# A change to a kernel

A Trainium2 kernel in raw Bass. Each change is traced through the code before it is run; then its result is given, and at the end why.

## The kernel

This version passes the check below. Parts that the changes do not touch are left out, as marked.

~~~python
import concourse.bass as bass
from concourse import mybir
from concourse.alu_op_type import AluOpType as ALU
from contextlib import ExitStack
F32 = mybir.dt.float32
BF16 = mybir.dt.bfloat16
I32 = mybir.dt.int32
ACT = mybir.ActivationFunctionType
AX = mybir.AxisListType
P = 128
LAP = 6
BIG = 1.0e38
# ... lines 13 to 16 left out
class Step:
    def __init__(self, t, lap, slot, rows):
        self.t, self.lap, self.slot, self.rows = t, lap, slot, rows
    def ring(self, depth):
        return self.slot % depth
    def div(self, depth):
        return self.lap * (LAP // depth) + self.slot // depth
    def after(self, depth):
        return not isinstance(self.t, int) or self.t >= depth
    def shift(self, by):
        over = (self.slot + by) // LAP
        return Step(self.t + by, self.lap + over, (self.slot + by) % LAP, P)
def ring_uses(tiles, depth, slot):
    return (tiles - slot + depth - 1) // depth
def walk(eng, full, unroll, tail_rows, body):
    for t in range(unroll):
        body(Step(t, 0, t, P))
    with eng.Fori(1, full // unroll) as lap:
        for k in range(unroll):
# ... lines 36 to 42 stand in the diff
    FULL, TAIL = N // P, N % P
    NT = FULL + 1
    C = D // P
    ET = 80
    EG = 4
    GROUPS = ET // EG
    PAD_NODE = ET * P - 1
# ... lines 50 to 55 stand in the diff
    POOL_SET = 10
    NG = 3
    LAPS_E = ET // (2 * EG)
    E_FULL, E_TAIL = src.shape[0] // P, src.shape[0] % P
    node_rows = nc.dram_tensor("node_rows", (N, WIDE), F32).ap()
    node_table = nc.dram_tensor("node_table", (N, TAB), F32).ap()
# ... lines 62 to 64 left out
    ctx = ExitStack()
    with ctx:
        def sb(name, shape, dt=F32):
            return ctx.enter_context(nc.sbuf_tensor(name, shape, dt))
        def sem(name):
            return ctx.enter_context(nc.semaphore(name))
        ident = sb("ident", [P, P])
# ... lines 72 to 74 left out
        wn = sb("wn", [P, D])
        table = sb("table", [P, NT + 1, TAB])
        logits = sb("logits", [P, NT, S])
        src_i = sb("src_i", [P, ET], I32)
        dst_i = sb("dst_i", [P, ET], I32)
        dst_f = sb("dst_f", [P, ET])
        hi_f = sb("hi_f", [P, ET])
        lo_f = sb("lo_f", [P, ET])
        iota_f = sb("iota_f", [P, P])
        flag_t = sb("flag_t", [P, ET])
        pos_i = sb("pos_i", [P, ET], I32)
        first_end = sb("first_end", [ET, 1], I32)
        chain = sb("chain", [ET, ET])
# ... lines 88 to 93 stand in the diff
        e_src = scratch("e_src", [ET, P], I32)
        e_dst = scratch("e_dst", [ET, P], I32)
        e_srcf = scratch("e_srcf", [ET, P])
        e_dstf = scratch("e_dstf", [ET, P])
        e_flag = scratch("e_flag", [ET, P])
        e_eq = scratch("e_eq", [ET, P])
# ... lines 100 to 121 left out
        ph = ExitStack()
# ... lines 123 to 161 left out
        ph = ExitStack()
# ... lines 163 to 172 left out
        uT = scratch("uT", [P, D])
# ... lines 174 to 180 left out
        mrun = scratch("mrun", [S, 2, 1])
        nneg = scratch("nneg", [S, 1])
        gmax = scratch("gmax", [S, 1])
        cc = scratch("cc", [P, 1])
        dT = scratch("dT", [S, NG * P])
        dsum = scratch("dsum", [S, 1])
# ... lines 187 to 208 stand in the diff
            return ps[:, b * 512 + at:b * 512 + at + n]
        def sems(names):
            return [sem(n) for n in names.split()]
        s_in, s_edge_in, s_edge_pad, s_dstp, s_ident, s_pool = sems("s_in s_edge_in s_edge_pad s_dstp s_ident s_pool")
        s_dve, s_pe, s_gp = sems("s_dve s_pe s_gp")
        s_copies, s_sq, s_slots = sems("s_copies s_sq s_slots")
        xa_in = [sem(f"xa_in_{i}") for i in range(6)]
        a_bn, a_mv, a_ve, a_rstd, a_hh, a_mr, a_tr, a_ev, a_att, a_row, a_tab, a_out = sems(
            "a_bn a_mv a_ve a_rstd a_hh a_mr a_tr a_ev a_att a_row a_tab a_out")
        a_st = [sem(f"a_st_{i}") for i in range(NU)]
        e_row = [sem(f"e_row_{i}") for i in range(2)]
        e_tab = [sem(f"e_tab_{i}") for i in range(2)]
        e_x = [sem(f"e_x_{i}") for i in range(XR)]
        e_out = [sem(f"e_out_{i}") for i in range(4)]
        e_ix, e_sc, e_lk, e_fb, e_dsc, e_tr, e_flag_ev, e_pm, e_sm, e_dif = sems(
            "e_ix e_sc e_lk e_fb e_dsc e_tr e_flag_ev e_pm e_sm e_dif")
        e_exp, e_back, e_em, e_hot, e_hist, e_deg, e_init = sems(
            "e_exp e_back e_em e_hot e_hist e_deg e_init")
        e_vv, e_same, e_mm, e_rl, e_z, e_lcp, e_mcp, e_go = sems("e_vv e_same e_mm e_rl e_z e_lcp e_mcp e_go")
        b_in, b_ff, b_fix, b_dve, b_pe, b_act = sems("b_in b_ff b_fix b_dve b_pe b_act")
        n_x = [sem(f"n_x_{i}") for i in range(3)]
        n_ag = [sem(f"n_ag_{i}") for i in range(3)]
        n_st = [sem(f"n_st_{i}") for i in range(3)]
        n_ix, n_mr, n_hh, n_t1, n_ev1, n_mm, n_sum, n_x1, n_bn, n_mv, n_u, n_sq = sems(
            "n_ix n_mr n_hh n_t1 n_ev1 n_mm n_sum n_x1 n_bn n_mv n_u n_sq")
        n_t3, n_ev3, n_lg, n_pw, n_gam, n_tok, n_L, n_keep, n_go = sems(
# ... lines 235 to 249 stand in the diff
                n[0] += 1
                ins.then_inc(s, 1)
                eng.wait_ge(s, n[0])
            return link
        block = ctx.enter_context(nc.Block())
        @block.sync
        def _(sp):
            sp.wait_ge(s_edge_pad, 2)
            for buf, lst in ((e_src, src), (e_dst, dst)):
                sp.dma_start(buf[0:E_FULL, :], lst[0:E_FULL * P].rearrange("(k p) -> k p", p=P)).then_inc(s_edge_in, 16)
                sp.dma_start(buf[E_FULL:E_FULL + 1, 0:E_TAIL],
                             lst[E_FULL * P:].rearrange("(a p) -> a p", a=1)).then_inc(s_edge_in, 16)
            sp.dma_start(wfc2[:, 0:DH], w_fc[:, :]).then_inc(s_in, 16)
            sp.dma_start(wfc2[:, DH:2 * DH], w_fc[:, :]).then_inc(s_in, 16)
            sp.dma_start(attn_sb[:, :], attn[:, :]).then_inc(s_in, 16)
            for half in range(2):
                rows = slice(half * DH, (half + 1) * DH)
                sp.dma_start(wfcT[rows, :], w_cat[DH:2 * DH, :]).then_inc(s_in, 16)
            sp.wait_ge(s_edge_pad, 3)
            for half in range(2):
                rows = slice(half * DH, (half + 1) * DH)
                sp.dma_start(wres[rows, rows], w_cat[0:DH, :]).then_inc(s_in, 16)
            sp.dma_start(slots_sb[:, :], slots[:, :]).then_inc(s_in, 16)
            sp.dma_start(scale_sb[:, :], scale.rearrange("(s a) -> s a", a=1)).then_inc(s_in, 16)
            sp.dma_start(wn[:, :], norm_w.partition_broadcast(P)).then_inc(s_in, 16)
            sp.wait_ge(s_edge_in, 64)
            sp.dma_start(dst_padded[:, :], e_dst[:, :]).then_inc(s_dstp, 16)
            def load_x(st):
                if st.after(6):
                    sp.wait_ge(a_hh, st.t - 5)
                sp.dma_start(xa[0:st.rows, st.slot, :], x[tile_rows(st), :]).then_inc(xa_in[st.slot], 16)
            def store_row(st):
                sp.wait_ge(a_row, st.t + 1)
                sp.dma_start(node_rows[tile_rows(st), :], frow[0:st.rows, st.slot, :]).then_inc(a_st[st.slot], 16)
# ... lines 284 to 291 left out
            sp.wait_ge(a_tab, NT)
            for i in range(NU):
                sp.wait_ge(a_st[i], 16 * ring_uses(NT, NU, i))
# ... lines 295 to 298 left out
            def rows_out(lap, k):
# ... lines 300 to 303 left out
                sp.dma_start(seg_rows[bass.ds(t * P, P), :], zo[:, k % 4, :]).then_inc(e_out[k % 4], 16)
# ... lines 305 to 316 left out
            sp.dma_start(rr[:, :], seg_rows.rearrange("(k p) r -> k p r", p=P)[:, P - 1, :]).then_inc(b_in, 16)
            sp.wait_ge(b_fix, 16)
            def store_x1(st):
                sp.wait_ge(n_x1, st.t + 1)
                sp.dma_start(x1_dram[tile_rows(st), :], x1[0:st.rows, st.ring(3), :]).then_inc(n_st[st.ring(3)], 16)
            def nodes_io(st):
# ... lines 323 to 353 stand in the diff
            walk(sp, FULL, NU, TAIL, store_out)
            for i in range(3):
                sp.wait_ge(o_out[i], 16 * ring_uses(NT, 3, i))
        @block.gpsimd
        def _(g):
# ... lines 359 to 361 left out
            g.memset(ident[:, :], 0.0).then_inc(s_ident, 1)
            for i, v in enumerate((-0.5, EPS, 1.0 + EPS, EPS * EPS)):
# ... lines 364 to 379 left out
            def rstd(st):
                b = st.ring(2)
                g.wait_ge(a_mv, st.t + 1)
                g.tensor_tensor(mva[:, b, 2:3], mva[:, b, 1:2], kc[:, 1:2], ALU.add).then_inc(a_ve, 1)
# ... lines 384 to 386 left out
            g.wait_ge(a_tab, NT)
            g.wait_ge(a_out, 16 * (FULL // NU + 1))
            for i in range(NU):
                g.wait_ge(a_st[i], 16 * ring_uses(NT, NU, i))
            def group_rows(lap, gb, first):
                if not first:
# ... lines 393 to 395 left out
                    g.sem_inc(e_go, 1)
                base = lap * XR + gb * EG
                g.tensor_copy(ix_s[:, gb, :], src_i[:, bass.ds(base, EG)]).then_inc(e_ix, 1)
                g.tensor_copy(ix_d[:, gb, :], dst_i[:, bass.ds(base, EG)]).then_inc(e_ix, 1)
# ... lines 400 to 402 left out
                g.sem_inc(e_go, 1)
# ... lines 404 to 408 left out
                for j in range(EG):
                    slot = gb * EG + j
                    if not first:
                        g.wait_ge(e_vv, (lap - 1) * XR + slot + 1)
                        g.sem_inc(e_go, 1)
                    g.indirect_dma_start(
                        out=xg[:, slot, :], out_offset=None, in_=node_rows[:, :],
                        in_offset=bass.IndirectOffsetOnAxis(ap=ix_s[:, gb, j:j + 1], axis=0))\
                        .then_inc(e_x[slot], 16)
# ... lines 418 to 425 left out
            g.indirect_dma_start(out=ff[:, :], out_offset=None, in_=seg_rows[:, :],
                                 in_offset=bass.IndirectOffsetOnAxis(ap=first_end[:, 0:1], axis=0)).then_inc(b_ff, 16)
            g.wait_ge(b_dve, 22)
            g.wait_ge(b_in, 16)
            g.indirect_dma_start(out=seg_rows[:, :], in_=ff[:, :], in_offset=None,
                                 out_offset=bass.IndirectOffsetOnAxis(ap=first_end[:, 0:1], axis=0)).then_inc(b_fix, 16)
            g.wait_ge(b_fix, 16)
            def gather(st, first):
                r, u = st.ring(3), st.t
                if not first:
                    g.wait_ge(n_sum, u - 2)
                    g.wait_ge(n_hh, u - 2)
                    g.wait_ge(n_ag[r], 16 * st.div(3))
                    g.sem_inc(n_go, 1)
                g.tensor_copy(ixn[:, r, :], pos_i[:, bass.ds(u, 1)]).then_inc(n_ix, 1)
                g.tensor_copy(mr[:, r, :], table[:, bass.ds(u, 1), SHIFT:RSTD + 1]).then_inc(n_mr, 1)
                g.memset(agg[:, r, :], 0.0).then_inc(n_ix, 1)
                g.wait_ge(n_ix, u * 2 + 2)
                g.sem_inc(n_go, 1)
                g.indirect_dma_start(out=agg[:, r, :], out_offset=None, in_=seg_rows[:, :],
                                     in_offset=bass.IndirectOffsetOnAxis(ap=ixn[:, r, :], axis=0),
                                     bounds_check=ET * P - 1, oob_is_err=False).then_inc(n_ag[r], 16)
            def norms(st):
# ... lines 449 to 453 left out
                g.tensor_tensor(pw[:, 1:2], pw[:, 0:1], kc[:, 3:4], ALU.add).then_inc(n_pw, 1)
# ... lines 455 to 464 left out
                g.sem_inc(n_go, 1)
# ... lines 466 to 472 left out
            def node_step(st):
                if not (isinstance(st.t, int) and st.t == FULL):
                    gather(st.shift(2), isinstance(st.t, int) and st.t == 0)
                if st.after(1):
                    norms(st.shift(-1))
            g.wait_ge(b_dve, 6)
            gather(Step(0, 0, 0, P), True)
            gather(Step(1, 0, 1, P), True)
            walk(g, FULL, NU, TAIL, node_step)
# ... lines 482 to 487 stand in the diff
                    g.sem_inc(n_go, 1)
                g.dma_start(xo[0:st.rows, st.slot, :], x1_dram[tile_rows(st), :]).then_inc(o_x[st.slot], 16)
            walk(g, FULL, NU, TAIL, load_x1)
        @block.tensor
        def _(pe):
            mm, tr = nc.tensor.matmul, nc.tensor.transpose
            pe.wait_ge(s_in, IN_DMAS)
            mm(bank(6, 2 * H), wfc2[:, :], attn_sb[:, :], start=True, stop=True).then_inc(s_pe, 1)
            pe.wait_ge(s_ident, 2)
            pe.wait_ge(s_dve, 4)
            for i, m in enumerate((e_srcf, e_dstf, e_flag)):
                last = tr(bank(7, ET, i * ET), m[:, :], ident[0:ET, 0:ET])
            last.then_inc(s_pe, 1)
# ... lines 501 to 505 left out
            for c in range(C):
                last = tr(bank(7, S, c * S), slots_sq[:, c * P:(c + 1) * P], ident[0:S, 0:S])
            last.then_inc(s_pe, 1)
            pe.wait_ge(s_dve, 23)
            def attention(st):
# ... lines 511 to 515 left out
                for c in range(C):
                    last = mm(bank(4 + 2 * b + c // 3, FC, c % 3 * FC), haT[:, b, c * P:(c + 1) * P], wfc[:, c, :],
                              start=True, stop=True)
                last.then_inc(a_att, 1)
            def stats_step(st):
# ... lines 521 to 524 left out
                for c in range(C):
                    last = tr(bank(2 * b, P, c * P), ha[:, b, c * P:(c + 1) * P], ident[:, :])
                last.then_inc(a_tr, 1)
# ... lines 528 to 531 left out
            pe.wait_ge(a_tab, NT)
            def group(lap, gb, first):
# ... lines 534 to 539 left out
                pe.sem_inc(e_go, 1)
# ... lines 541 to 546 left out
                for j in range(EG):
                    last = mm(ps[0:ET, 6 * 512:6 * 512 + P], hot_hi[:, gb, j, :], hot_lo[:, gb, j, :],
                              start=(j == 0), stop=(j == EG - 1))
                last.then_inc(e_hist, 1)
# ... lines 551 to 554 left out
                pe.sem_inc(e_go, 1)
                tr(bank(5, EG * H), eeT[:, :], ident[0:EG * H, 0:EG * H])
                tr(bank(5, EG * H, EG * H), smax[:, :], ident[0:EG * H, 0:EG * H]).then_inc(e_back, 1)
# ... lines 558 to 576 left out
            mm(ps[0:ET, 7 * 512:7 * 512 + 1], tri[:, :], cum[:, P - 1:P], start=True, stop=True).then_inc(b_pe, 1)
            pe.wait_ge(b_dve, 5)
            tr(bank(7, ET, 256), pos_f[:, :], ident[0:ET, 0:ET]).then_inc(b_pe, 1)
            pe.wait_ge(b_dve, 7)
            HH = H // 2
            for i in range(2):
                last = mm(ps[0:ET, i * 512:i * 512 + HH * ET], ones[0:ET, 0:ET],
                          bd[:, i * HH:(i + 1) * HH, :].rearrange("j h k -> j (h k)"), start=True, stop=True)
            last.then_inc(b_pe, 1)
            pe.wait_ge(b_act, 1)
            for h in range(H):
                at = (2 + h // HH) * 512 + (h % HH) * ET
                last = tr(ps[0:ET, at:at + ET], be[:, h, :], ident[0:ET, 0:ET])
            last.then_inc(b_pe, 1)
            pe.wait_ge(b_dve, 15)
            for h in range(H):
                mm(ps[0:ET, 4 * 512 + h * DH:4 * 512 + (h + 1) * DH], bwT[:, h, :], rr[:, h * DH:(h + 1) * DH],
                   start=True, stop=True)
                last = mm(ps[0:ET, 6 * 512 + h:6 * 512 + h + 1], bwT[:, h, :], ones[0:ET, 0:1], start=True, stop=True)
            last.then_inc(b_pe, 1)
            def x_transposes(st):
                pe.wait_ge(n_hh, st.t + 1)
                for c in range(C):
                    last = tr(bank(0, P, c * P), hn[:, st.ring(3), c * P:(c + 1) * P], ident[:, :])
                last.then_inc(n_t1, 1)
            def slot_logits(st):
# ... lines 603 to 605 left out
                for c in range(C):
                    last = mm(bank(5, S), uT[:, c * P:(c + 1) * P], slT[:, c, :], start=(c == 0), stop=(c == C - 1))
                last.then_inc(n_lg, 1)
            def group_transpose(q, tiles, rows, first):
# ... lines 610 to 612 left out
                pe.sem_inc(n_go, 1)
                for j in range(tiles):
                    last = tr(ps[0:S, 6 * 512 + j * P:6 * 512 + j * P + rows], lg[0:rows, j, :],
                              ident[0:rows, 0:rows])
                last.then_inc(g_lt, 1)
            def group_back(q, tiles, rows):
                pe.wait_ge(g_exp, q + 1)
                pe.sem_inc(n_go, 1)
                for j in range(tiles):
                    last = tr(ps[0:rows, 6 * 512 + j * S:6 * 512 + (j + 1) * S], dT[:, j * P:j * P + rows],
                       ident[0:S, 0:S])
                last.then_inc(g_back, 1)
            def group_inputs(q, tiles, rows, s0, first):
# ... lines 626 to 628 left out
                for j in range(tiles):
                    for half in range(2):
                        last = mm(ps[half * S:(half + 1) * S, 7 * 512:7 * 512 + HD],
                                  pg[0:rows, j, :], uu[0:rows, s0 + j, half * HD:(half + 1) * HD],
                                  start=(j == 0), stop=(j == tiles - 1))
                last.then_inc(g_y, 1)
            def x_products(st):
# ... lines 636 to 638 left out
                for c in range(C):
                    last = mm(bank(3, P, c * P), hnT[:, c * P:(c + 1) * P], wres[:, :], start=True, stop=True)
                last.then_inc(n_mm, 1)
            def u_transposes(st):
                pe.wait_ge(n_u, st.t + 1)
                for c in range(C):
                    last = tr(bank(0, P, c * P), uu[:, st.slot, c * P:(c + 1) * P], ident[:, :])
                last.then_inc(n_t3, 1)
# ... lines 647 to 671 left out
            last_step = Step(FULL, FULL // NU, 0, P)
            slot_logits(last_step.shift(-1))
            pe.wait_ge(n_ev3, FULL)
# ... lines 675 to 678 left out
            group_inputs(QL - 1, NG, P, NG, False)
            group_transpose(QL, 1, TAIL, False)
            group_back(QL, 1, TAIL)
            group_inputs(QL, 1, TAIL, 0, False)
            pe.wait_ge(f_d, 3)
            for c in range(C):
# ... lines 685 to 736 stand in the diff
        def _(act):
            def copy(o, i):
                return nc.scalar.activation(o, i, ACT.Copy)
            act.wait_ge(s_in, IN_DMAS)
            nc.scalar.activation(slots_sq[:, :], slots_sb[:, :], ACT.Square, accum_out=s_norm[:, 0:1]).then_inc(s_sq, 1)
            def table_out(t0, k, rows):
                act.dma_start(node_table[bass.ds(t0 * P, (k - 1) * P + rows), :]
                              .rearrange("(k p) c -> p k c", k=k),
                              table[0:rows, bass.ds(t0, k), :]).then_inc(a_out, 16)
            def rows_of(st):
                b, f = st.ring(2), st.slot
                out2 = ps[:, (4 + 2 * b) * 512:(6 + 2 * b) * 512].rearrange("p (k n) -> p k n", n=512)[:, :, 0:3 * FC]
                if st.after(NU):
                    act.wait_ge(a_st[f], 16 * st.lap)
                copy(frow[:, f, :].rearrange("p (k n) -> p k n", k=2), out2).then_inc(a_row, 1)
                copy(table[:, bass.ds(st.t, 1), 0:H].rearrange("p t (k c i) -> p (t k) c i", k=2, i=2),
                     out2.rearrange("p k (c f) -> p k c f", f=FC)[:, :, :, A2C:FC]).then_inc(a_tab, 1)
            def stats_step(st):
# ... lines 755 to 758 left out
                copy(haT[:, b, :], bank(2 * b, D)).then_inc(a_ev, 1)
# ... lines 760 to 770 left out
            act.wait_ge(a_tab, NT)
            act.wait_ge(a_mr, NT)
            table_out(FULL - NU, NU, P)
            table_out(FULL, 1, TAIL)
            def group(lap, gb, first):
# ... lines 776 to 779 left out
                copy(flagT[:, 0:P], ps[0:EG * H, 4 * 512 + P:4 * 512 + 2 * P]).then_inc(e_flag_ev, 1)
# ... lines 781 to 785 left out
                for j in range(EG):
# ... lines 787 to 789 left out
                    copy(zo[:, j, D + H:ROW], eem[:, gb, 1, j, :]).then_inc(e_mcp, 1)
# ... lines 791 to 799 left out
            def hh(st):
                r = st.ring(3)
                act.wait_ge(n_x[r], 16 * st.div(3) + 16)
# ... lines 803 to 805 left out
                nc.scalar.activation(hn[:, r, :], xn[:, r, :], ACT.Identity, bias=mr[:, r, 0:1], scale=mr[:, r, 1:2])\
                    .then_inc(n_hh, 1)
            def ev1(st):
# ... lines 809 to 811 left out
                copy(hnT[:, :], bank(0, D)).then_inc(n_ev1, 1)
            def keep(st):
                act.wait_ge(n_L, st.t + 1)
                copy(logits[:, bass.ds(st.t, 1), :], lg[:, st.ring(3), :]).then_inc(n_keep, 1)
# ... lines 816 to 833 left out
            def ev3(st):
# ... lines 835 to 837 left out
                copy(uT[:, :], bank(0, D)).then_inc(n_ev3, 1)
            def node_step(st):
# ... lines 840 to 848 left out
                if st.slot % NG == 1 and st.after(4):
                    group_exp(st.div(3) - 1, (st.slot // NG + 1) % 2, NG * P, isinstance(st.t, int) and st.t < 6)
            act.wait_ge(b_fix, 16)
            hh(Step(0, 0, 0, P))
            hh(Step(1, 0, 1, P))
            ev1(Step(0, 0, 0, P))
            walk(act, FULL, NU, TAIL, node_step)
            last_step = Step(FULL, FULL // NU, 0, P)
            square(last_step)
            ev3(last_step)
            keep(last_step.shift(-1))
            keep(last_step)
            QL = FULL // NG
            group_exp(QL - 1, (QL - 1) % 2, NG * P, False)
# ... lines 863 to 894 stand in the diff
            link(v.tensor_tensor(e_eq[:, 1:P], e_dstf[:, 1:P], e_dstf[:, 0:P - 1], ALU.not_equal))
            dve.wait_ge(s_copies, 2)
            link(v.tensor_scalar(e_flag[:, 1:P], e_eq[:, 1:P], -BIG, None, ALU.mult))
            dve.wait_ge(s_ident, 2)
            dve.wait_ge(s_pe, 2)
            v.tensor_copy(src_i[:, :], bank(7, ET)).then_inc(s_copies, 1)
            v.tensor_copy(flag_t[:, :], bank(7, ET, 2 * ET)).then_inc(s_copies, 1)
            v.tensor_scalar(dst_i[:, :], bank(7, ET, ET), float(N - 1), None, ALU.min).then_inc(s_copies, 1)
            v.tensor_copy(dst_ti[:, :], bank(7, ET, ET)).then_inc(s_copies, 1)
            link(v.tensor_copy(sel_last[:, :], ident[:, P - 1:P].broadcast_to([P, ET])))
            link(v.tensor_copy(dst_f[:, :], bank(7, ET, ET)))
# ... lines 906 to 920 left out
            link(v.tensor_tensor(e_eq[:, 0:ET], tri[:, :], ident[0:ET, 0:ET], ALU.add))
            link(v.tensor_scalar(e_eq[:, 0:ET], e_eq[:, 0:ET], -1.0, 1.0, ALU.mult, ALU.add))
            link(v.tensor_tensor(chain[:, :], chain[:, :], e_eq[:, 0:ET], ALU.mult))
            link(v.tensor_scalar(chain[:, :], chain[:, :], -1.0, BIG, ALU.add, ALU.mult))
            for half in range(2):
                for part in range(2):
                    at = half + part * H
                    link(v.tensor_copy(
                        wfc[half * DH:(half + 1) * DH, :, A1C + 2 * part + half:A1C + 2 * part + half + 1],
                        ps[half * DH:(half + 1) * DH, 6 * 512 + at:6 * 512 + part * H + H:2].unsqueeze(2)))
            dve.wait_ge(s_in, IN_DMAS)
# ... lines 932 to 937 stand in the diff
            dve.wait_ge(s_pe, 4)
            link(v.tensor_copy(slT[:, :, :].rearrange("p c s -> p (c s)"), bank(7, C * S)))
            def normalise(st):
                b = st.ring(2)
                dve.wait_ge(a_rstd, st.t + 1)
                if st.after(2):
                    dve.wait_ge(a_tr, st.t - 1)
                v.tensor_scalar(ha[:, b, :], xa[:, st.slot, :], mva[:, b, 0:1], mva[:, b, 3:4], ALU.subtract, ALU.mult)\
                    .then_inc(a_hh, 1)
                v.scalar_tensor_tensor(table[:, bass.ds(st.t, 1), SHIFT:SHIFT + 1], mva[:, b, 0:1].unsqueeze(1), -1.0,
                                       mva[:, b, 3:4].unsqueeze(1), ALU.mult, ALU.mult)
                v.tensor_copy(table[:, bass.ds(st.t, 1), RSTD:RSTD + 1], mva[:, b, 3:4].unsqueeze(1)).then_inc(a_mr, 1)
            def stats_step(st):
                b = st.ring(2)
                dve.wait_ge(xa_in[st.slot], 16 * (st.lap + 1))
                v.bn_stats(bna[:, b, 0:6], xa[:, st.slot, 0:512])
                v.bn_stats(bna[:, b, 6:12], xa[:, st.slot, 512:D]).then_inc(a_bn, 1)
# ... lines 955 to 962 left out
            dve.wait_ge(a_tab, NT)
            for i in range(NU):
                dve.wait_ge(a_st[i], 16 * ring_uses(NT, NU, i))
# ... lines 966 to 968 left out
            def group(lap, gb, first, early):
# ... lines 970 to 974 left out
                v.tensor_tensor(sc[:, :, :].rearrange("p k (c i) -> p k c i", i=2),
                                xg[:, gb * EG:(gb + 1) * EG, :]
                                .rearrange("p k (c f) -> p k c f", f=FC)[:, :, :, A1C:A1C + 2],
                                tg_d[:, gb, :, 0:H].rearrange("p k (c i) -> p k c i", i=2), ALU.add).then_inc(e_sc, 1)
# ... lines 979 to 988 left out
                v.tensor_copy(dsc[:, gb, :], dst_f[:, bass.ds(t0, EG)]).then_inc(e_dsc, 1)
                dve.wait_ge(e_tr, n + 1)
                dve.wait_ge(e_flag_ev, n + 1)
                v.tensor_tensor_scan(pmax[:, :], flagT[:, 0:P], ps[0:EG * H, 4 * 512:4 * 512 + P], -BIG,
                                     ALU.add, ALU.max).then_inc(e_pm, 1)
                dve.wait_ge(e_pm, n + 1)
                v.tensor_tensor_scan(smax[:, ::-1], flagT[:, P:0:-1], pmax[:, ::-1], -BIG,
                                     ALU.add, ALU.max).then_inc(e_sm, 1)
                dve.wait_ge(e_hist, n + 1)
                v.tensor_tensor(deg[:, :], deg[:, :], ps[0:ET, 6 * 512:6 * 512 + P], ALU.add).then_inc(e_deg, 1)
                dve.wait_ge(e_sm, n + 1)
                v.tensor_tensor(dif[:, :], ps[0:EG * H, 4 * 512:4 * 512 + P], smax[:, :], ALU.subtract).then_inc(e_dif, 1)
# ... lines 1001 to 1003 left out
                v.tensor_copy(eem[:, gb, :, :, :].rearrange("p a k h -> p (a k h)"), bank(5, 2 * EG * H)).then_inc(e_em, 1)
# ... lines 1005 to 1007 left out
                def rows(j):
# ... lines 1009 to 1013 left out
                    v.tensor_tensor(
# ... lines 1015 to 1018 left out
                        .broadcast_to([P, C, 2, DH]), ALU.mult).then_inc(e_vv, 1)
                def sums(j):
                    t, b = t0 + j, j % 2
                    dve.wait_ge(e_mm, t + 1)
                    v.reciprocal(rl[:, b, :], bank(2 * b + 1, H, D - 512)).then_inc(e_rl, 1)
                    if not first:
                        dve.wait_ge(e_out[j], 16 * n)
                    v.tensor_copy(zo[:, j, D:D + H], bank(2 * b + 1, H, D - 512)).then_inc(e_lcp, 1)
# ... lines 1027 to 1058 left out
            HH = H // 2
# ... lines 1060 to 1093 left out
            def logits_of(st):
# ... lines 1095 to 1097 left out
                if st.after(3):
                    dve.wait_ge(g_lt, st.div(3))
                    dve.wait_ge(n_keep, st.t - 2)
                v.tensor_scalar(lg[:, r, :], bank(5, S), tok[:, r, :], None, ALU.mult).then_inc(n_L, 1)
            def group_max(q, par, cols):
                dve.wait_ge(g_lt, q + 1)
                v.tensor_reduce(gmax[:, :], ps[0:S, 6 * 512:6 * 512 + cols], AX.X, ALU.max).then_inc(g_max, 1)
# ... lines 1105 to 1108 left out
            def group_scale(q, first):
# ... lines 1110 to 1113 left out
                v.scalar_tensor_tensor(lrun[:, :], lrun[:, :], cc[0:S, :], dsum[:, :], ALU.mult, ALU.add).then_inc(g_l, 1)
                v.tensor_copy(cc[S:2 * S, :], cc[0:S, :]).then_inc(g_cd, 1)
            def group_weights(q, tiles, rows, s0):
                dve.wait_ge(g_back, q + 1)
                dve.wait_ge(n_gam, q * NG + tiles)
                v.tensor_tensor(pg[0:rows, 0:tiles, :],
                                ps[0:rows, 6 * 512:6 * 512 + tiles * S].rearrange("p (k s) -> p k s", s=S),
                                gam[0:rows, s0:s0 + tiles, :].broadcast_to([rows, tiles, S]), ALU.mult).then_inc(g_pg, 1)
            def group_sum(q):
                dve.wait_ge(g_y, q + 1)
                dve.wait_ge(g_cd, q + 1)
                v.scalar_tensor_tensor(ysum[:, :], ysum[:, :], cc[:, :], bank(7, HD), ALU.mult, ALU.add).then_inc(g_ya, 1)
            def node_step(st):
                r, k = st.ring(3), st.slot % NG
                dve.wait_ge(n_mm, st.t + 1)
                if st.after(3):
                    dve.wait_ge(n_st[r], 16 * st.div(3))
                dve.wait_ge(n_ag[r], 16 * st.div(3) + 16)
                v.tensor_tensor(gat[:, :], bank(3, D), agg[:, r, 0:D], ALU.add).then_inc(n_sum, 1)
                dve.wait_ge(n_sum, st.t + 1)
                v.scalar_tensor_tensor(x1[:, r, :], gat[:, :], 0.0, xn[:, r, :], ALU.max, ALU.add).then_inc(n_x1, 1)
# ... lines 1135 to 1138 left out
                dve.sem_inc(n_go, 1)
# ... lines 1140 to 1145 left out
                v.scalar_tensor_tensor(uu[:, st.slot, :], x1[:, r, :], mvn[:, r, 0:1], wn[:, :],
                                       ALU.subtract, ALU.mult).then_inc(n_u, 1)
# ... lines 1148 to 1164 left out
            group_max(QL, QL % 2, TAIL)
            group_scale(QL, False)
            group_weights(QL, 1, TAIL, 0)
            group_sum(QL)
            link = chain_of(dve, f_d)
            dve.wait_ge(g_l, QL + 1)
            dve.wait_ge(g_ya, QL + 1)
            link(v.reciprocal(rlr[0:S, :], lrun[:, :]))
            link(v.tensor_copy(rlr[S:2 * S, :], rlr[0:S, :]))
            link(v.tensor_scalar(ysum[:, :], ysum[:, :], rlr[:, :], None, ALU.mult))
            dve.wait_ge(f_p, 1)
# ... lines 1176 to 1183 stand in the diff
            dve.wait_ge(o_cexp, 1)
            cw(v.tensor_reduce(tsum[:, :], logits[:, :, :], AX.X, ALU.add))
# ... lines 1186 to 1198 stand in the diff
                if st.after(3):
                    dve.wait_ge(o_out[st.ring(3)], 16 * st.div(3))
                dve.wait_ge(o_mm, st.t + 1)
                v.tensor_tensor(oo[:, st.ring(3), :], bank(2 * b, D), xo[:, st.slot, :], ALU.add).then_inc(o_o, 1)
            walk(dve, FULL, NU, TAIL, out_step)
def kernel(**inputs):
# ... lines 1205 to 1207 left out
    from concourse.bass_utils import run_bass_kernel_spmd as _run
    a = {k: _np.asarray(v) for k, v in inputs.items()}
    arrays = {
        "x": a["x"], "src": a["src"], "dst": a["dst"],
        "w_cat": _np.concatenate([a["L0_gnn_W_res"].T, a["L0_gnn_W_fc"].T], axis=0),
# ... lines 1213 to 1219 stand in the diff
    nc = _bacc.Bacc("TRN2", target_bir_lowering=False, num_devices=1)
    args = [nc.dram_tensor(k, v.shape, _mybir.dt.from_np(v.dtype), kind="ExternalInput").ap()
            for k, v in arrays.items()]
    out = nc.dram_tensor("out", a["x"].shape, F32, kind="ExternalOutput").ap()
    build(nc, *args, out)
    r = _run(nc, [arrays], core_ids=[0])
    return r.results[0]["out"]
~~~

## The check

Each version is built for the chip and then run in the instruction-level simulator with its race detector on. The run must end, and the outputs must be finite and agree with the reference within bounds. A version can fail by a data race, a semaphore race, a deadlock, NaN or inf, wrong values, a read of memory that it has not written, or a refusal by the build. The simulator fills memory that was never written with NaN and refuses most reads of bytes that still belong to an earlier tile.

## Change 1, to the kernel above

~~~diff
--- before.py
+++ after.py
@@ -36,7 +36,7 @@
             body(Step(lap * unroll + k, lap, k, P))
     if tail_rows:
         body(Step(full, full // unroll, 0, tail_rows))
-def build(nc, x, src, dst, w_cat, w_fc, attn, slots, scale, w1, b1t, w2, b2, norm_w, out):
+def build(nc, x, src, dst, w_cat, w_fc, attn, slots, scale, w1, b1, w2, b2, norm_w, out):
     N, D = x.shape
     H, DH = attn.shape[1] // 2, w_fc.shape[0]
     S, _, F = w1.shape
@@ -50,6 +50,9 @@
     ROW = D + 2 * H
     NU = LAP
     HD = D // 2
+    G = 4
+    GR = P // G
+    QUADS = S // G
     FC = 2 * DH + 4
     A1C, A2C = 2 * DH, 2 * DH + 2
     WIDE = C * FC
@@ -88,6 +91,16 @@
         tri = sb("tri", [ET, ET])
         kc = sb("kc", [P, 4])
         ones = sb("ones", [P, P])
+        ident_b = sb("ident_b", [P, P], BF16)
+        yT = sb("yT", [P, C, S])
+        rlr = sb("rlr", [P, 1])
+        zeros = sb("zeros", [P, G, C])
+        w1b = sb("w1b", [P, 2, G, C * F])
+        w2b = sb("w2b", [F, 2, G, D])
+        yw = sb("yw", [P, 2, G, C, GR])
+        hw = sb("hw", [F, 2, G, GR])
+        tmax = sb("tmax", [P, NT])
+        tsum = sb("tsum", [P, NT])
         ph = ExitStack()
         def scratch(name, shape, dt=F32):
             return ph.enter_context(nc.sbuf_tensor(name, shape, dt))
@@ -187,22 +200,23 @@
         lrun = scratch("lrun", [S, 1])
         pg = scratch("pg", [P, NG, S])
         ysum = scratch("ysum", [P, HD])
-        yT = scratch("yT", [P, C, S])
-        w1b = scratch("w1b", [P, 4, 2, C * F])
-        w2b = scratch("w2b", [F, 4, 2, D])
-        b1_sb = scratch("b1_sb", [F, S])
-        hpre = scratch("hpre", [F, S])
-        hT = scratch("hT", [F, S])
-        rlr = scratch("rlr", [P, 1])
-        y2T = scratch("y2T", [P, C * S])
-        b2_sb = scratch("b2_sb", [S, D])
-        y2 = scratch("y2", [S, D])
+        ph.close()
+        ph = ExitStack()
+        e12 = scratch("e12", [P, NT, P], BF16)
+        e13 = scratch("e13", [P, NT, P], BF16)
+        b1_sb = scratch("b1_sb", [P, F])
+        hpre = scratch("hpre", [P, F])
+        hact = scratch("hact", [P, F])
+        hT = scratch("hT", [F, P])
+        b2_sb = scratch("b2_sb", [P, D])
+        y2 = scratch("y2", [P, D])
+        yf = scratch("yf", [P, D])
+        y_a = scratch("y_a", [P, D], BF16)
+        y_b = scratch("y_b", [P, D], BF16)
+        y_c = scratch("y_c", [P, D], BF16)
         xo = scratch("xo", [P, 6, D])
         oo = scratch("oo", [P, 3, D])
-        tmax = scratch("tmax", [P, NT])
-        tsum = scratch("tsum", [P, NT])
-        ex = scratch("ex", [P, 2, S])
-        exT = scratch("exT", [S, 2, P])
+        exT = scratch("exT", [P, 2, 2 * P], BF16)
         ph.close()
         ps = ctx.enter_context(nc.psum_tensor("ps", [P, 8 * 512], F32))
         def bank(b, n=512, at=0):
@@ -235,15 +249,17 @@
             "n_t3 n_ev3 n_lg n_pw n_gam n_tok n_L n_keep n_go")
         g_init, g_lt, g_max, g_new, g_neg, g_exp, g_c, g_cd, g_back, g_pg, g_y, g_l, g_ya = sems(
             "g_init g_lt g_max g_new g_neg g_exp g_c g_cd g_back g_pg g_y g_l g_ya")
-        f_in, f_d, f_p, f_a, f_h, f_y = sems("f_in f_d f_p f_a f_h f_y")
-        f_w1 = [sem(f"f_w1_{i}") for i in range(4)]
-        f_w2 = [sem(f"f_w2_{i}") for i in range(4)]
+        f_in, f_d, f_p, f_a, f_h, f_y, f_win, f_hwin, f_zero, f_yf = sems("f_in f_d f_p f_a f_h f_y f_win f_hwin f_zero f_yf")
+        f_w1 = [sem(f"f_w1_{i}") for i in range(2)]
+        f_w2 = [sem(f"f_w2_{i}") for i in range(2)]
         o_x = [sem(f"o_x_{i}") for i in range(6)]
         o_out = [sem(f"o_out_{i}") for i in range(3)]
         o_cw, o_cexp, o_ex, o_t, o_ev, o_mm, o_o = sems("o_cw o_cexp o_ex o_t o_ev o_mm o_o")
         IN_DMAS = 16 * 10
         def tile_rows(st):
             return bass.ds(st.t * P, st.rows)
+        CW = 10
+        F_OUT = 14
         def chain_of(eng, s, start=0):
             n = [start]
             def link(ins):
@@ -323,31 +339,36 @@
                 if st.after(3):
                     store_x1(st.shift(-3))
                 sp.dma_start(xn[0:st.rows, st.ring(3), :], x[tile_rows(st), :]).then_inc(n_x[st.ring(3)], 16)
-            sp.dma_start(b1_sb[:, :], b1t[:, :]).then_inc(f_in, 16)
-            sp.dma_start(b2_sb[:, :], b2[:, :]).then_inc(f_in, 16)
-            def load_w1(lap, q):
-                sp.dma_start(w1b[:, q, :, :], w1[bass.ds(lap * 8 + 2 * q, 2)]
-                             .rearrange("s (p c) f -> p s (c f)", p=P)).then_inc(f_w1[q], 16)
-            def load_w2(lap, q):
-                sp.dma_start(w2b[:, q, :, :], w2[bass.ds(lap * 8 + 2 * q, 2)]
-                             .rearrange("s f d -> f s d")).then_inc(f_w2[q], 16)
+            def load_w1(lap, k):
+                sp.dma_start(w1b[:, k, :, :], w1[bass.ds(lap * 2 * G + k * G, G)]
+                             .rearrange("s (p c) f -> p s (c f)", p=P)).then_inc(f_w1[k], 16)
+            def load_w2(lap, k):
+                sp.dma_start(w2b[:, k, :, :], w2[bass.ds(lap * 2 * G + k * G, G)]
+                             .rearrange("s f d -> f s d")).then_inc(f_w2[k], 16)
+            for k in range(2):
+                load_w1(0, k)
+                load_w2(0, k)
             walk(sp, FULL, NU, TAIL, nodes_io)
             for t in range(NT - 3, NT):
                 store_x1(Step(t, t // NU, t % NU, P if t < FULL else TAIL))
                 if t == NT - 3:
                     sp.dma_start(xn[:, NT % 3, :], x[N - P:N, :]).then_inc(n_x[NT % 3], 16)
-            for q in range(4):
-                load_w1(0, q)
-            for q in range(4):
-                load_w2(0, q)
-            with sp.Fori(1, S // 8) as lap:
-                for q in range(4):
-                    sp.wait_ge(f_h, lap * 4 + q - 3)
-                    load_w1(lap, q)
-            with sp.Fori(1, S // 8) as lap:
-                for q in range(4):
-                    sp.wait_ge(f_y, lap * 4 + q - 3)
-                    load_w2(lap, q)
+            with sp.Fori(1, QUADS // 2) as lap:
+                for k in range(2):
+                    sp.wait_ge(f_h, lap * 2 + k - 1)
+                    load_w1(lap, k)
+            sp.wait_ge(f_zero, 5)
+            for j in range(G):
+                for buf, vec in ((b1_sb, b1), (b2_sb, b2)):
+                    sp.dma_start(buf[j * GR:j * GR + QUADS, :], vec.rearrange("(i j) f -> j i f", j=G)[j]).then_inc(f_in, 16)
+            with sp.Fori(1, QUADS // 2) as lap:
+                for k in range(2):
+                    sp.wait_ge(f_y, lap * 2 + k - 1)
+                    load_w2(lap, k)
+            sp.wait_ge(f_d, F_OUT)
+            for half in range(2):
+                for j in range(G):
+                    sp.dma_start(yf[half * S + j:half * S + S:G, :], y2[j * GR:j * GR + QUADS, :]).then_inc(f_yf, 16)
             def store_out(st):
                 sp.wait_ge(o_o, st.t + 1)
                 sp.dma_start(out[tile_rows(st), :], oo[0:st.rows, st.ring(3), :]).then_inc(o_out[st.ring(3)], 16)
@@ -482,6 +503,12 @@
             norms(Step(FULL, FULL // NU, 0, P))
             for i in range(3):
                 g.wait_ge(n_st[i], 16 * ring_uses(NT, 3, i))
+            g.wait_ge(f_p, 1)
+            for i in range(3):
+                g.wait_ge(n_ag[i], 16 * ring_uses(NT + 1, 3, i))
+            g.wait_ge(n_x[NT % 3], 16 * ring_uses(NT + 1, 3, NT % 3))
+            g.wait_ge(n_hh, NT + 1)
+            g.wait_ge(n_keep, NT)
             def load_x1(st):
                 if st.after(6):
                     g.wait_ge(o_o, st.t - 5)
@@ -685,52 +712,62 @@
                 last = tr(ps[0:S, c * P:(c + 1) * P], ysum[:, c:HD:C], ident[:, :])
             last.then_inc(f_p, 1)
             pe.wait_ge(f_d, 5)
-            def first_products(lap):
-                for q in range(4):
-                    pe.wait_ge(f_w1[q], 16 * (lap + 1))
-                    for e in range(2):
-                        s = lap * 8 + 2 * q + e
-                        for c in range(C):
-                            last = mm(ps[0:F, bass.ds(s, 1)], w1b[:, q, e, c * F:(c + 1) * F],
-                                      yT[:, c, bass.ds(s, 1)], start=(c == 0), stop=(c == C - 1))
+            def first_products(lap, first, last_lap):
+                for k in range(2):
+                    n = lap * 2 + k
+                    pe.wait_ge(f_w1[k], 16 * (lap + 1))
+                    pe.wait_ge(f_win, n + 1)
+                    for c in range(C):
+                        for j in range(G):
+                            last = mm(ps[j * GR:(j + 1) * GR, j * 512:j * 512 + F], yw[:, k, j, c, :],
+                                      w1b[:, k, j, c * F:(c + 1) * F],
+                                      start=(first and k == 0 and c == 0), stop=(last_lap and k == 1 and c == C - 1))
                     last.then_inc(f_h, 1)
-            def second_products(lap):
-                for q in range(4):
-                    pe.wait_ge(f_w2[q], 16 * (lap + 1))
-                    for e in range(2):
-                        s = lap * 8 + 2 * q + e
-                        for c in range(C):
-                            last = mm(ps[:, bass.ds(512 + c * S + s, 1)], w2b[:, q, e, c * P:(c + 1) * P],
-                                      hT[:, bass.ds(s, 1)], start=True, stop=True)
+            def second_products(lap, first, last_lap):
+                for k in range(2):
+                    n = lap * 2 + k
+                    pe.wait_ge(f_w2[k], 16 * (lap + 1))
+                    pe.wait_ge(f_hwin, n + 1)
+                    for at, width in ((0, 512), (512, D - 512)):
+                        for j in range(G):
+                            last = mm(ps[j * GR:(j + 1) * GR, 2 * j * 512 + at:2 * j * 512 + at + width],
+                                      hw[:, k, j, :], w2b[:, k, j, at:at + width],
+                                      start=(first and k == 0), stop=(last_lap and k == 1))
                     last.then_inc(f_y, 1)
-            first_products(0)
-            with pe.Fori(1, S // 8) as lap:
-                first_products(lap)
+            LAPS_F = QUADS // 2
+            first_products(0, True, False)
+            with pe.Fori(1, LAPS_F - 1) as lap:
+                first_products(lap, False, False)
+            first_products(LAPS_F - 1, False, True)
             pe.wait_ge(f_a, 1)
-            second_products(0)
-            with pe.Fori(1, S // 8) as lap:
-                second_products(lap)
-            pe.wait_ge(f_d, 7)
-            for c in range(C):
-                last = tr(ps[0:S, 2 * 512 + c * P:2 * 512 + (c + 1) * P], y2T[:, c * S:(c + 1) * S], ident[:, :])
-            last.then_inc(f_p, 1)
+            tr(ps[0:F, 4 * 512:4 * 512 + P], hact[:, :], ident[:, :]).then_inc(f_p, 1)
+            second_products(0, True, False)
+            with pe.Fori(1, LAPS_F - 1) as lap:
+                second_products(lap, False, False)
+            second_products(LAPS_F - 1, False, True)
             def mix(st):
                 b = st.ring(2)
                 pe.wait_ge(o_ev, st.t + 1)
                 if st.after(2):
                     pe.wait_ge(o_o, st.t - 1)
-                mm(bank(2 * b), exT[:, b, :], y2[:, 0:512], start=True, stop=True)
-                mm(bank(2 * b + 1, D - 512), exT[:, b, :], y2[:, 512:D], start=True, stop=True).then_inc(o_mm, 1)
+                parts = ((0, y_a), (0, y_b), (P, y_c))
+                for at, width in ((0, 512), (512, D - 512)):
+                    for i, (e, y) in enumerate(parts):
+                        last = mm(bank(2 * b, width, at), exT[:, b, e:e + P], y[:, at:at + width],
+                                  start=(i == 0), stop=(i == len(parts) - 1))
+                last.then_inc(o_mm, 1)
             def out_step(st):
                 b = st.ring(2)
-                pe.wait_ge(o_ex, st.t + 1)
                 if st.after(2):
                     pe.wait_ge(o_ev, st.t - 1)
-                pe.sem_inc(n_go, 1)
-                tr(ps[0:S, (4 + b) * 512:(4 + b) * 512 + P], ex[:, b, :], ident[:, :]).then_inc(o_t, 1)
+                mm(bank(4 + b, P), e12[:, bass.ds(st.t, 1), :].rearrange("p t e -> p (t e)"), ident_b[:, :],
+                   start=True, stop=True)
+                mm(bank(4 + b, P, P), e13[:, bass.ds(st.t, 1), :].rearrange("p t e -> p (t e)"), ident_b[:, :],
+                   start=True, stop=True).then_inc(o_t, 1)
                 if st.after(1):
                     mix(st.shift(-1))
-            pe.wait_ge(f_d, 8)
+            pe.wait_ge(o_cw, CW)
+            pe.wait_ge(f_d, F_OUT + 5)
             walk(pe, FULL, NU, TAIL, out_step)
             mix(Step(FULL, FULL // NU, 0, P))
         @block.scalar
@@ -863,32 +900,24 @@
             group_exp(QL, QL % 2, TAIL, False)
             act.wait_ge(o_cw, 2)
             nc.scalar.activation(logits[:, :, :], logits[:, :, :], ACT.Exp).then_inc(o_cexp, 1)
-            act.wait_ge(f_d, 6)
-            nc.scalar.activation(hT[:, :], hpre[:, :], ACT.Gelu).then_inc(f_a, 1)
-            def weights_of(t, b):
-                return copy(ex[:, b, :], logits[:, bass.ds(t, 1), :]).then_inc(o_ex, 1)
+            act.wait_ge(f_d, 5 + G)
+            nc.scalar.activation(hact[:, :], hpre[:, :], ACT.Gelu).then_inc(f_a, 1)
             def weights_T(st):
                 b = st.ring(2)
                 act.wait_ge(o_t, st.t + 1)
                 if st.after(2):
                     act.wait_ge(o_mm, st.t - 1)
-                copy(exT[:, b, :], ps[0:S, (4 + b) * 512:(4 + b) * 512 + P]).then_inc(o_ev, 1)
-            def out_step(st):
-                if st.after(1):
-                    weights_T(st.shift(-1))
-                    if not (isinstance(st.t, int) and st.t == FULL):
-                        weights_of(st.t + 1, (st.slot + 1) % 2)
-            act.wait_ge(o_cw, 5)
-            weights_of(0, 0)
-            weights_of(1, 1)
-            walk(act, FULL, NU, TAIL, out_step)
-            weights_T(Step(FULL, FULL // NU, 0, P))
+                copy(exT[:, b, :], bank(4 + b, 2 * P)).then_inc(o_ev, 1)
+            walk(act, FULL, NU, TAIL, weights_T)
         @block.vector
         def _(dve):
             v = nc.vector
             link = chain_of(dve, s_dve)
             dve.wait_ge(s_edge_in, 64)
             v.memset(e_flag[:, 0:1], 0.0).then_inc(s_copies, 1)
+            v.memset(yw[:, :, :, :, :], 0.0).then_inc(f_zero, 1)
+            v.memset(hw[:, :, :, :], 0.0).then_inc(f_zero, 1)
+            v.memset(zeros[:, :, :], 0.0).then_inc(f_zero, 1)
             v.memset(wfc[:, :, :], 0.0).then_inc(s_copies, 1)
             link(v.tensor_copy(e_srcf[:, :], e_src[:, :]))
             link(v.tensor_copy(e_dstf[:, :], e_dst[:, :]))
@@ -932,6 +961,7 @@
             for half in range(2):
                 rows = slice(half * DH, (half + 1) * DH)
                 link(v.tensor_copy(wfc[rows, :, rows], wfcT[rows, :].unsqueeze(1).broadcast_to([DH, C, DH])))
+            v.tensor_copy(ident_b[:, :], ident[:, :])
             dve.wait_ge(s_gp, 2)
             v.tensor_scalar(slots_sq[:, :], slots_sb[:, :], s_norm[:, 2:3], scale_sb[:, :], ALU.mult, ALU.mult)\
                 .then_inc(s_slots, 1)
@@ -1176,8 +1206,28 @@
             for half in range(2):
                 link(v.tensor_copy(yT[half * S:(half + 1) * S, :, :],
                                    ps[0:S, 0:C * P].rearrange("p (c q) -> p c q", q=P)[:, :, half * S:(half + 1) * S]))
+            def first_windows(lap, first):
+                for k in range(2):
+                    n = lap * 2 + k
+                    if not first:
+                        dve.wait_ge(f_h, n - 1)
+                        v.tensor_copy(yw[:, k, :, :, bass.ds(n - 2, 1)].rearrange("p j c a -> p j (c a)"),
+                                      zeros[:, :, :])
+                    v.tensor_copy(yw[:, k, :, :, bass.ds(n, 1)].rearrange("p j c a -> p j (c a)"),
+                                  yT[:, :, bass.ds(n * G, G)].rearrange("p c j -> p j c")).then_inc(f_win, 1)
+            dve.wait_ge(f_zero, 3)
+            first_windows(0, True)
+            with dve.Fori(1, QUADS // 2) as lap:
+                first_windows(lap, False)
             cw = chain_of(dve, o_cw)
             dve.wait_ge(n_keep, NT)
+            for i in range(3):
+                dve.wait_ge(n_st[i], 16 * ring_uses(NT, 3, i))
+                dve.wait_ge(n_ag[i], 16 * ring_uses(NT + 1, 3, i))
+            dve.wait_ge(n_x[NT % 3], 16 * ring_uses(NT + 1, 3, NT % 3))
+            dve.wait_ge(n_hh, NT + 1)
+            v.memset(b1_sb[:, :], 0.0).then_inc(f_zero, 1)
+            v.memset(b2_sb[:, :], 0.0).then_inc(f_zero, 1)
             cw(v.tensor_reduce(tmax[:, :], logits[:, :, :], AX.X, ALU.max))
             cw(v.tensor_tensor(logits[:, :, :], logits[:, :, :], tmax[:, :].unsqueeze(2).broadcast_to([P, NT, S]),
                                ALU.subtract))
@@ -1186,13 +1236,39 @@
             cw(v.reciprocal(tsum[:, :], tsum[:, :]))
             cw(v.tensor_tensor(logits[:, :, :], logits[:, :, :], tsum[:, :].unsqueeze(2).broadcast_to([P, NT, S]),
                                ALU.mult))
-            dve.wait_ge(f_in, 32)
-            dve.wait_ge(f_h, S // 2)
-            link(v.tensor_tensor(hpre[:, :], ps[0:F, 0:S], b1_sb[:, :], ALU.add))
-            dve.wait_ge(f_y, S // 2)
-            link(v.tensor_copy(y2T[:, :], bank(1, C * S)))
+            cw(v.tensor_copy(e12[:, :, 0:S], logits[:, :, :]))
+            cw(v.tensor_copy(e13[:, :, 0:S], e12[:, :, 0:S]))
+            cw(v.tensor_tensor(logits[:, :, :], logits[:, :, :], e12[:, :, 0:S], ALU.subtract))
+            cw(v.tensor_copy(e12[:, :, S:2 * S], logits[:, :, :]))
+            cw(v.tensor_tensor(e13[:, :, S:2 * S], logits[:, :, :], e12[:, :, S:2 * S], ALU.subtract))
+            dve.wait_ge(f_in, 16 * 2 * G)
+            dve.wait_ge(f_h, QUADS)
+            for j in range(G):
+                rows = slice(j * GR, (j + 1) * GR)
+                link(v.tensor_tensor(hpre[rows, :], ps[rows, j * 512:j * 512 + F], b1_sb[rows, :], ALU.add))
             dve.wait_ge(f_p, 2)
-            link(v.tensor_tensor(y2[:, :], ps[0:S, 2 * 512:2 * 512 + D], b2_sb[:, :], ALU.add))
+            link(v.tensor_copy(hT[:, :], ps[0:F, 4 * 512:4 * 512 + P]))
+            def second_windows(lap, first):
+                for k in range(2):
+                    n = lap * 2 + k
+                    if not first:
+                        dve.wait_ge(f_y, n - 1)
+                        v.tensor_copy(hw[:, k, :, bass.ds(n - 2, 1)], zeros[0:F, :, 0:1])
+                    v.tensor_copy(hw[:, k, :, bass.ds(n, 1)],
+                                  hT[:, :].rearrange("f (j i) -> f j i", j=G)[:, :, bass.ds(n, 1)]).then_inc(f_hwin, 1)
+            second_windows(0, True)
+            with dve.Fori(1, QUADS // 2) as lap:
+                second_windows(lap, False)
+            dve.wait_ge(f_y, QUADS)
+            for j in range(G):
+                rows = slice(j * GR, (j + 1) * GR)
+                link(v.tensor_tensor(y2[rows, :], ps[rows, 2 * j * 512:2 * j * 512 + D], b2_sb[rows, :], ALU.add))
+            dve.wait_ge(f_yf, 16 * 2 * G)
+            link(v.tensor_copy(y_a[:, :], yf[:, :]))
+            link(v.tensor_tensor(yf[:, :], yf[:, :], y_a[:, :], ALU.subtract))
+            link(v.tensor_copy(y_b[:, :], yf[:, :]))
+            link(v.tensor_tensor(y_c[0:S, :], yf[0:S, :], y_b[0:S, :], ALU.subtract))
+            link(v.tensor_copy(y_c[S:2 * S, :], y_a[S:2 * S, :]))
             def out_step(st):
                 b = st.ring(2)
                 dve.wait_ge(o_x[st.slot], 16 * (st.lap + 1))
@@ -1213,7 +1289,7 @@
         "w_fc": a["L0_gnn_W_fc"],
         "attn": _np.concatenate([a["L0_gnn_attn_l"].T, a["L0_gnn_attn_r"].T], axis=1),
         "slots": a["L0_ffn_slots"], "scale": a["L0_ffn_scale"],
-        "w1": a["L0_ffn_fc1_weight"], "b1t": a["L0_ffn_fc1_bias"].T,
+        "w1": a["L0_ffn_fc1_weight"], "b1": a["L0_ffn_fc1_bias"],
         "w2": a["L0_ffn_fc2_weight"], "b2": a["L0_ffn_fc2_bias"], "norm_w": a["L0_ffn_norm_weight"],
     }
     arrays = {k: _np.ascontiguousarray(v) for k, v in arrays.items()}
~~~

### Trace

**1. The hunks in order.**
- Signature: `b1t` becomes `b1`. Constants `G=4`, `GR=32`, `QUADS=S//4`.
- Persistent buffers: `ident_b`, `yT`, `rlr`, `zeros`, `w1b`, `w2b`, `yw`, `hw`, `tmax`, `tsum`.
- Scratch: `ph.close()` now falls after `ysum`, so `e12` to `exT`, with `xo` and `oo`, lie over the node phase.
- Semaphores: `f_win`, `f_hwin`, `f_zero`, `f_yf` added; `f_w1` and `f_w2` shrink to two each; `CW=10`, `F_OUT=14`.
- SP: early weight loads, two refill loops, bias loads, scatter into `yf`.
- GpSimd: waits before `load_x1`.
- PE: quadrant products, transpose in bank 4, bf16 output products.
- ACT: `hact`, then `weights_T` only.
- DVE: zeroing, windows, waits, bf16 splits.
- Host: bias no longer transposed.

**2. Sizes.** The `yT` copies give 2S = P, so S=64, QUADS=16. The bank split gives 512 < D ≤ 1024, and HD in one bank fits D=768, C=6. N is not printed. FULL is a multiple of 6; 78, with NT=79, suits ET=80 and is used for trips. F is at most 128, since it is a partition count. The new persistent bytes are at most w1b 24576 + w2b 24576 + yw 6144 + hw 1024 + yT 1536 plus about 1 KiB. The final phase needs e12 and e13 40448, xo 18432, oo 9216, and about 17 KiB of the rest. With logits at 20224 and the other tables, the estimate is near 185 KiB against about 208 KiB. The exact total cannot be formed because allocations are left out.

**3. Do the overlaid buffers meet a late node access?** DVE's first write there is `v.memset(b1_sb...)`. Before it stand `f_p>=1`, `n_keep>=NT`, all `n_st`, all `n_ag`, `n_x[NT % 3]` and `n_hh>=NT+1`. Gathers run for t=0..79, so `ring_uses(80,3,i)` is 27, 27, 26; the loads on slot 79%3=1 are t=1,4,...,79, which is 27. `f_p` covers PE's reads of `uu`, `pg`, `dT` and `ysum`. ACT's `square` and `ev3` precede `keep(last_step)` on a strict FIFO engine, and its later `group_exp` is consumed through PE and DVE. The dummy gather and dummy `hh` are exactly what the +1 counts catch. Closed.

**4. Does GpSimd write `xo` too early?** It holds for `n_st`, `f_p>=1`, `n_ag`, `n_x`, `n_hh` and `n_keep`. `f_p>=1` follows `pe.wait_ge(f_d, 3)`, so DVE's node work is over. Its own norms precede on its queue and feed `group_weights`. SP writes `b1_sb` only after `f_zero>=5` (3 early memsets + 2), and `yf` only after `f_d>=14`. ACT writes `hact` after `f_d>=9`. All inherit DVE's waits.

**5. First windows.** n=0: column 0 of `yw[:,0]` gets slots 0..3, `f_win`=1. n=1: buffer 1, `f_win`=2. n=2: `f_h>=1`, column 0 cleared, column 2 written, `f_win`=3. n=9: `f_h>=8`, column 7 cleared. n=15: `f_h>=14`, column 13 cleared. PE's window n-2 brings `f_h` to n-1, so no write meets a reader. `yT` is complete through `link`, and the zero fill through `dve.wait_ge(f_zero, 3)`. Each window contributes only to row n of each quadrant, since its other columns are zero.

**6. The PSUM groups.** PE writes `ps[j*32:(j+1)*32, j*512:...+F]`, bank j and quadrant j. Start falls only at n=0, c=0, once per j. Could one start clear another group's bits? The Trainium skill's PSUM page makes the zero region one bank by the written quadrants; the four are disjoint. Column tiles at 0, 32, 64 and 96 are legal by its TensorE page. PE waits `f_d>=5`, after DVE has read banks 0 and 1. Rows 16 to 31 of each quadrant get true zeros. The laps are 0, 1..6, 7, with stop at n=15.

**7. Weight refills and deadlock.** Load n waits `f_h >= n-1`; lap 1, k=0 needs 1, lap 7, k=1 needs 14. `f_w1[k]` reaches 16*(lap+1), with one transfer outstanding. SP then waits `f_zero>=5`; DVE gets there after its 16 windows, which need only PE and these loads, and after node stores already issued by SP. The `f_y` refills come after the bias loads, and PE's second products need `f_hwin`, which DVE gives after `f_in>=128` (8 DMAs). No cycle.

**8. Chain counts.** `f_d`: 3 for the normalisation, 2 for `yT`, 4 for `hpre` = 9 = `5 + G`; `hT` 10; `y2` 14 = `F_OUT`; five splits 19. `o_cw`: 5 before the splits, 10 after. `f_p` goes 1, then 2 at the `hact` transpose. `f_yf` gets 8 x 16 = 128. All agree.

**9. Second products.** `hT[f, j*32+i]` is viewed as (j i), and window n takes i=n, slot 4n+j, matching `w2[lap*8+k*4 ...]`. Output banks are 2j and 2j+1 in quadrant j; each bank has one group. Bank 4 carried the transpose, but `f_hwin` comes after the linked copy to `hT`. For `hw`, column n-2 is cleared after `f_y>=n-1`. The inputs of `hpre` and `y2` share their start quadrant.

**10. Bias and `yf` rows.** `"(i j) f -> j i f"[j]` gives 16 rows for partitions 32j..32j+15; the rest is memset. `yf[half*S+j : half*S+S : 4]` has 16 rows for every j and holds slot 4i+j. The partition step is in dim 0, which the skill's DMA page accepts. All of `yf` is written before `y_a` reads it.

**11. The output product.** Rows of `e12` are e1,e2 and of `e13` e1,e3. The three products give (e1+e2)ya + (e1+e2)yb + e1·yc + e3·ya, an adequate three-part split. Both operands are bf16 and PSUM is fp32. In bank 4+b the second start clears bits, not data, so the first transpose survives. `ident_b` has no increment, but PE waits for much later DVE instructions.

**12. Output ring.** t=0, 1: no reuse waits. t=2: PE needs `o_ev>=1`; ACT at t=2 needs `o_mm>=1`, which PE gave at its step 1. A middle t=40 needs `o_ev>=39` and `o_mm>=39`, both earlier. The tail t=78 follows the same order, then the final `mix`. The removed `o_ex` wait is replaced by `o_cw>=10`. Stale tail rows stay finite through the softmax if the left-out node lines keep `lg` finite; they could poison the identity product only with NaN.

**13. Operand forms.** Is the merge `"p j c a -> p j (c a)"` legal with c stride 32 and a=1? One stride describes the six elements, so the pattern exists; how the builder treats it is not shown.

**14. Weighing.** No fault was found. The riskiest access is the final-phase scratch over node buffers, closed by `dve.wait_ge(n_ag[i], 16 * ring_uses(NT + 1, 3, i))` and `dve.wait_ge(n_hh, NT + 1)`, with their GpSimd twins. The residue is a build refusal over space or an operand form. The forecast is a pass.

Verdict before the run: it passes the check (chance of passing: 79 in 100).

### Result

The version passed the check.

## Why change 1 passed

A near version failed with a data race:

~~~text
RaceCondition: Single-core race (core 0)
WRITE(xo) without proper synchronization with prior op READ(uT) which is PE instruction #3593, but this WRITE is only synchronized with PE instructions through #3577. The current op is SDMA packets on SWDGE queue 0 (qPoolDynamic) engines 0,1,2,3,4,5,6,7,8,9,10,11,12,13,14,15 (#244 on engine 0).
Prior Instruction I-2778 :  PE Matmult wait:S[n_L]>=78 out=[dt.float32@ps_set+2560:[[4096, 128], [1, 64]]] in=[dt.float32@slT_set:[[384, 128], [1, 64]], dt.float32@uT_set:[[768, 128], [1, 128]]] start_tensor_calc=True stop_tensor_calc=False tile_size=(128, 128) tile_position=(0, 0) 
[cut]
~~~

From that version to this one:

~~~diff
--- before.py
+++ after.py
@@ -504,4 +504,10 @@
             for i in range(3):
                 g.wait_ge(n_st[i], 16 * ring_uses(NT, 3, i))
+            g.wait_ge(f_p, 1)
+            for i in range(3):
+                g.wait_ge(n_ag[i], 16 * ring_uses(NT + 1, 3, i))
+            g.wait_ge(n_x[NT % 3], 16 * ring_uses(NT + 1, 3, NT % 3))
+            g.wait_ge(n_hh, NT + 1)
+            g.wait_ge(n_keep, NT)
             def load_x1(st):
                 if st.after(6):
@@ -1218,4 +1224,7 @@
             for i in range(3):
                 dve.wait_ge(n_st[i], 16 * ring_uses(NT, 3, i))
+                dve.wait_ge(n_ag[i], 16 * ring_uses(NT + 1, 3, i))
+            dve.wait_ge(n_x[NT % 3], 16 * ring_uses(NT + 1, 3, NT % 3))
+            dve.wait_ge(n_hh, NT + 1)
             v.memset(b1_sb[:, :], 0.0).then_inc(f_zero, 1)
             v.memset(b2_sb[:, :], 0.0).then_inc(f_zero, 1)
~~~

`xo` is written by GpSimd-issued DMAs and now lies in the scratch phase opened after `ysum`, over node buffers such as `uT`. The waits on `n_st` prove that the `x1` stores finished, with the work those stores had waited for, but not the work derived from `x1` afterwards. For the last tile, `uu` is computed from `x1`, transposed, copied to `uT` and read by the logits matmul. None of that feeds a store counted by `n_st`.

The near version's message shows this: WRITE(xo) on `qPoolDynamic` against PE #3593, a matmul whose input is `uT_set`, with PE known only through #3577.

The differing lines put `g.wait_ge(f_p, 1)` before `load_x1`. PE raises `f_p` on its `ysum` transposes, issued after `pe.wait_ge(f_d, 3)` and so after all its node matmuls. The Trainium skill's TensorE page says matmuls complete in program order, so that increment covers the `uT` read. `g.wait_ge(n_keep, NT)` follows the same tile's logits to their copy.

The `n_ag`, `n_x` and `n_hh` waits cover the extra gather, the extra `x` load and the extra `hh`. No run shows which of these waits is needed alone. The deciding rule is that reused bytes need an ordering against every prior reader, as in the message, and against every prior writer, such as the extra gather.

On a chip. No chip run of this version is shown, and a pass in the simulator leaves that open.

The trace in hindsight. The forecast was right. Step 4 decided it with the GpSimd waits, on step 3's finding that `f_p` follows PE's node reads. Step 3 lists `uu`, `pg`, `dT` and `ysum` but does not name `uT`, the buffer in the message; the same wait covers it. The pass settles the build doubts of steps 2 and 13, space and the merged `(c a)` pattern, and in the simulator the finite tail rows of step 12. Steps 2 and 12 rested on left-out lines; the message's strides of 768 for `uT` and 384 for `slT` confirm D=768 and S=64.

To carry over. When a scratch phase is closed earlier so that late buffers overlay node buffers, check for each engine or DMA queue's first write that its waits reach the last reader and the last writer of every overlaid buffer; a store count on one result does not cover work derived from it afterwards.
